# Re-banking of the second layer's support and edge projections, with earlier starts for tensor-engine work and a re-spaced vector prologue

A Trainium2 kernel in raw Bass, reviewed for correctness before it was run.

## The reference

~~~python
import numpy as np
import jax
import jax.numpy as jnp
def _softmax(x, axis=-1):
    return jax.nn.softmax(x, axis=axis)
def _gelu(x):
    return jax.nn.gelu(x, approximate=True)
def _silu(x):
    return jax.nn.silu(x)
def _sigmoid(x):
    return jax.nn.sigmoid(x)
def _layernorm(x, axis=-1, eps=1e-05):
    m = jnp.mean(x, axis=axis, keepdims=True)
    v = jnp.var(x, axis=axis, keepdims=True)
    return (x - m) / jnp.sqrt(v + eps)
def _scatter_add(tgt, idx, src, axis=0):
    return tgt.at[idx].add(src)
def _segment_sum(src, seg, n):
    return jax.ops.segment_sum(src, seg, n)
kernel_name = 'mk_adj_preln_d2_adj_r2_e0e623'
def setup_inputs(seed: int=0):
    np.random.seed(seed)
    _w = jnp.asarray
    def _rec_inputs():
        import jax
        import jax.numpy as jnp
        _gk = jax.random.key(seed)
        x = -0.0005963 + 1.001 * jax.random.normal(jax.random.fold_in(_gk, 1), (3327, 256), jnp.float32)
        _w = (1.0 + jnp.arange(3327, dtype=jnp.float32)) ** (-0.5)
        _w = _w / _w.mean()
        _pij = jnp.clip(0.00240457 * _w[:, None] * _w[None, :], 0.0, 1.0)
        _a = jax.random.uniform(jax.random.fold_in(_gk, 2), (3327, 3327)) < _pij
        _af = _a.astype(jnp.float32)
        adj = _af
        return (x, adj)
    x, adj = _rec_inputs()
    def _L0_gnn_setup():
        import jax, jax.numpy as jnp
        import numpy as np
        N = 3072
        D_IN = 256
        D_OUT = 256
        DENSITY = 0.005
        key = jax.random.key(seed)
        ks = jax.random.split(key, 12)
        x = jax.random.normal(ks[0], (N, D_IN), dtype=jnp.float32)
        adj_a = (jax.random.uniform(ks[1], (N, N)) < DENSITY).astype(jnp.float32)
        adj_b = (jax.random.uniform(ks[2], (N, N)) < DENSITY).astype(jnp.float32)
        W_sa = jax.random.normal(ks[3], (D_IN, D_OUT), dtype=jnp.float32) * (1.414 / np.sqrt(D_IN + D_OUT))
        a_sa = jax.random.normal(ks[4], (1, 2 * D_OUT), dtype=jnp.float32) * (1.414 / np.sqrt(1 + 2 * D_OUT))
        stdv = 1.0 / np.sqrt(D_OUT)
        W_gcnb = jax.random.uniform(ks[5], (D_IN, D_OUT), minval=-stdv, maxval=stdv, dtype=jnp.float32)
        b_gcnb = jax.random.uniform(ks[6], (D_OUT,), minval=-stdv, maxval=stdv, dtype=jnp.float32)
        s = 1.0 / np.sqrt(2 * D_IN)
        Wa = jax.random.uniform(ks[7], (1, 2 * D_IN), minval=-s, maxval=s, dtype=jnp.float32)
        ba = jax.random.uniform(ks[8], (1,), minval=-s, maxval=s, dtype=jnp.float32)
        Wb = jax.random.uniform(ks[9], (1, 2 * D_IN), minval=-s, maxval=s, dtype=jnp.float32)
        bb = jax.random.uniform(ks[10], (1,), minval=-s, maxval=s, dtype=jnp.float32)
        return {'x': x, 'adj_a': adj_a, 'adj_b': adj_b, 'W_sa': W_sa, 'a_sa': a_sa, 'W_gcnb': W_gcnb, 'b_gcnb': b_gcnb, 'Wa': Wa, 'ba': ba, 'Wb': Wb, 'bb': bb}
    _L0_gnn_all = _L0_gnn_setup()
    _L0_gnn_in = {k: v for k, v in _L0_gnn_all.items() if k in ('W_sa', 'a_sa', 'W_gcnb', 'b_gcnb', 'Wa', 'ba', 'Wb', 'bb')}
    del _L0_gnn_all
    def _L1_gnn_setup():
        import jax, jax.numpy as jnp
        import numpy as np
        N = 4096
        D_IN = 256
        D_OUT = 256
        NEG_BIG = -9000000000000000.0
        key = jax.random.key(seed)
        kx, ka, kw, kb, kn, ke = jax.random.split(key, 6)
        x = jax.random.normal(kx, (N, D_IN), dtype=jnp.float32)
        adj = (jax.random.uniform(ka, (N, N)) > 0.9).astype(jnp.float32)
        stdv = 1.0 / np.sqrt(D_OUT)
        weight = jax.random.uniform(kw, (D_IN, D_OUT), minval=-stdv, maxval=stdv, dtype=jnp.float32)
        bias = jax.random.uniform(kb, (D_OUT,), minval=-stdv, maxval=stdv, dtype=jnp.float32)
        node_w = jax.random.uniform(kn, (D_IN, 1), minval=-1.0, maxval=1.0, dtype=jnp.float32)
        stdv_e = 1.0 / np.sqrt(D_IN)
        edge_w = jax.random.uniform(ke, (D_IN, D_IN), minval=-stdv_e, maxval=stdv_e, dtype=jnp.float32)
        return {'x': x, 'adj': adj, 'weight': weight, 'bias': bias, 'node_w': node_w, 'edge_w': edge_w}
    _L1_gnn_all = _L1_gnn_setup()
    _L1_gnn_in = {k: v for k, v in _L1_gnn_all.items() if k in ('weight', 'bias', 'node_w', 'edge_w')}
    del _L1_gnn_all
    return {'x': x, 'adj': adj, 'L0_gnn_W_sa': _L0_gnn_in['W_sa'], 'L0_gnn_a_sa': _L0_gnn_in['a_sa'], 'L0_gnn_W_gcnb': _L0_gnn_in['W_gcnb'], 'L0_gnn_b_gcnb': _L0_gnn_in['b_gcnb'], 'L0_gnn_Wa': _L0_gnn_in['Wa'], 'L0_gnn_ba': _L0_gnn_in['ba'], 'L0_gnn_Wb': _L0_gnn_in['Wb'], 'L0_gnn_bb': _L0_gnn_in['bb'], 'L1_gnn_weight': _L1_gnn_in['weight'], 'L1_gnn_bias': _L1_gnn_in['bias'], 'L1_gnn_node_w': _L1_gnn_in['node_w'], 'L1_gnn_edge_w': _L1_gnn_in['edge_w']}
def reference(x, adj, L0_gnn_W_sa, L0_gnn_a_sa, L0_gnn_W_gcnb, L0_gnn_b_gcnb, L0_gnn_Wa, L0_gnn_ba, L0_gnn_Wb, L0_gnn_bb, L1_gnn_weight, L1_gnn_bias, L1_gnn_node_w, L1_gnn_edge_w):
    import jax
    import jax.numpy as jnp
    def _L0_gnn_ref(x, adj_a, adj_b, W_sa, a_sa, W_gcnb, b_gcnb, Wa, ba, Wb, bb):
        import jax, jax.numpy as jnp
        import numpy as np
        N = 3072
        D_IN = 256
        D_OUT = 256
        DENSITY = 0.005
        type_sum_a = adj_a @ x
        type_sum_b = adj_b @ x
        attn_a = jax.nn.sigmoid(jnp.concatenate([type_sum_a, x], axis=1) @ Wa.T + ba)
        attn_b = jax.nn.sigmoid(jnp.concatenate([type_sum_b, x], axis=1) @ Wb.T + bb)
        h = x @ W_sa
        Hd = h.shape[1]
        s_left = h @ a_sa[0, :Hd]
        s_right = h @ a_sa[0, Hd:]
        scores = s_left[:, None] + s_right[None, :]
        e = jnp.where(adj_a != 0, jnp.exp(-jax.nn.leaky_relu(scores, 0.01)), 0.0)
        attn = e / (jnp.sum(e, axis=1, keepdims=True) + 1e-05)
        x_a = attn @ h
        x_b = adj_b @ (x @ W_gcnb) + b_gcnb
        return jax.nn.sigmoid(attn_a * x_a + attn_b * x_b)
    def _L1_gnn_ref(x, adj, weight, bias, node_w, edge_w):
        import jax, jax.numpy as jnp
        import numpy as np
        N = 4096
        D_IN = 256
        D_OUT = 256
        NEG_BIG = -9000000000000000.0
        node_att = jax.nn.softmax(x @ node_w, axis=0)
        h = x @ edge_w
        e = h @ h.T
        e = jnp.where(adj > 0, e, NEG_BIG)
        edge_att = jax.nn.softmax(e, axis=1)
        combined_att = node_att * edge_att
        support = x @ weight
        output = adj * combined_att @ support
        return output + bias
    h = jnp.maximum(_layernorm(x, axis=-1), 0.0)
    x = x + _L0_gnn_ref(h, adj, adj, L0_gnn_W_sa, L0_gnn_a_sa, L0_gnn_W_gcnb, L0_gnn_b_gcnb, L0_gnn_Wa, L0_gnn_ba, L0_gnn_Wb, L0_gnn_bb)
    h = jnp.maximum(_layernorm(x, axis=-1), 0.0)
    x = x + _L1_gnn_ref(h, adj, L1_gnn_weight, L1_gnn_bias, L1_gnn_node_w, L1_gnn_edge_w)
    return x
_drawn_inputs = setup_inputs
def setup_inputs(seed=0):
    import zlib
    import numpy as np
    out = dict(_drawn_inputs(seed))
    spreads = {}
    factors = {'L0_gnn_a_sa': 8.0,
     'L0_gnn_b_gcnb': 8.0,
     'L0_gnn_Wa': 4.339,
     'L1_gnn_weight': 8.0,
     'L1_gnn_node_w': 8.0,
     'L1_gnn_edge_w': 8.0}
    for name, (base, spread) in spreads.items():
        noise = np.random.default_rng([zlib.crc32(name.encode()), seed]).standard_normal(out[name].shape)
        drawn = base * np.exp(spread * noise) if base else spread * noise
        out[name] = jnp.asarray(drawn.astype(out[name].dtype))
    for name, factor in factors.items():
        out[name] = (out[name] * factor).astype(out[name].dtype)
    return out
~~~

## The kernel before

This version passed the check below.

Parts that the change does not touch are left out, as marked.

~~~python
from contextlib import ExitStack
import concourse.bass as bass
from concourse import mybir
from concourse.alu_op_type import AluOpType as ALU
ACT = mybir.ActivationFunctionType
F32, F16, BF16, U32, I32 = mybir.dt.float32, mybir.dt.float16, mybir.dt.bfloat16, mybir.dt.uint32, mybir.dt.int32
X, XY = mybir.AxisListType.X, mybir.AxisListType.XY
P = 128
BANK = 512
H_SCALE = 16.0
W_TOP = 64.0
OUT_SCALE = 1.0 / 16.0
UNSCALE = 1.0 / (H_SCALE * W_TOP * OUT_SCALE)
G_SCALE = 1024.0
MASKED = 1.0e30
LN_EXP_SCALE = 8.317766166719343
EPS_LN, EPS_ATT = 1e-5, 1e-5
RSQRT_BITS = 1597463007.0
SA, GC, ED, WT, ND, SM = 0, 256, 512, 768, 1024, 1025
WCOLS = 1032
GROUPS = [(SA, 256), (GC, 256), (ED, 256), (WT, 256), (ND, 1), (SM, 6)]
SPLITS = [(ND, 7), (GC, 256), (SA, 256), (ED, 512)]
G_SA, G_GC, G_ED, G_WT, G_ND, G_SM = range(6)
U_R, U_L = SM + 4, SM + 5
def build(nc, x, adj, W_sa, a_sa, W_gcnb, b_gcnb, Wa, ba, Wb, bb, weight, bias, node_w, edge_w, out):
    N, D = x.shape
    KC = D // P
    T = -(-N // P)
    NP = T * P
    TAIL = N - (T - 1) * P
    assert D == 256 and T % 2 == 0 and 0 < TAIL < P
    CHUNKS = [(c, min(BANK, NP - c)) for c in range(0, NP, BANK)]
    NCH = len(CHUNKS)
    CV = D + 2
    BPB = BANK // P
    GROUPS_T = [(g, min(2 * BPB, T - g)) for g in range(0, T, 2 * BPB)]
    NG = len(GROUPS_T)
    X_PARTS = [(0, 6), (6, 6), (12, 6), (18, T - 18)]
    W_LOADS = 11
    RB = 4
    LOOPED = (T - RB) // RB * RB
    SUP = 4
    assert NG == 4
    assert NCH == 7
    PAIRS = T // 2
    SB = 4
    assert PAIRS % 2 == 1 and PAIRS > 2 * SB
    with ExitStack() as ctx:
        def sb(name, shape, dt=F32):
            return ctx.enter_context(nc.sbuf_tensor(name, shape, dt))
        def sem(name):
            return ctx.enter_context(nc.semaphore(name))
# ... lines 53 to 111 left out
        chain_t = chain[:, :, :].rearrange("p b (t i) -> p b t i", i=P)
        run_max = slb[:, 0:BANK]
        wall = chain[:, 0, 0:KC * WCOLS].rearrange("p (k c) -> p k c", k=KC)
        arow = chain[:, 1, 0:2 * D].rearrange("p (q c) -> p q c", q=2)
        scrap = chain[:, 1, 2 * D:4 * D].rearrange("p (q c) -> p q c", q=2)
        smr = chain[0:6, 1, :]
        def col(n):
            return cvec[:, n:n + 1]
        srmin, nmx, nmx_all, gbias, zmax, zmax_all, zsum, zsum_all, zinv, l1scale, lnb, fac, lowest = map(col, range(13))
        adj_turned = nc.dram_tensor("adj_turned", [T, P, NP], F16, kind="Internal").ap()
        sl_row = nc.dram_tensor("sl_row", [1, NP], F32, kind="Internal").ap()
        tb = [ctx.enter_context(nc.psum_tensor(f"turn{k}", [P, BANK], F32)) for k in range(4)]
        acc_a = [ctx.enter_context(nc.psum_tensor(f"acc_a{b}", [P, BANK], F32)) for b in range(2)]
        acc_b = [ctx.enter_context(nc.psum_tensor(f"acc_b{b}", [P, BANK], F32)) for b in range(2)]
        sc_bank, mx_bank, bc_bank = tb, acc_a[0], acc_a[1]
        edge_bank = [[acc_a[0], acc_a[1]], [tb[2], tb[3]]]
        y_bank, v_bank = tb, acc_a + acc_b
        tb16 = [bank[:, :].bitcast(F16) for bank in tb]
        pad_zero = sem("pad_zero")
        x_loaded = [sem(f"x_loaded{n}") for n in range(len(X_PARTS))]
        cast_ok = sem("cast_ok")
        w_pow2 = sem("w_pow2")
        w_loaded, b_loaded = sem("w_loaded"), sem("b_loaded")
        adj_ready = [sem(f"adj_ready{b}") for b in range(2)]
        adj_pad = sem("adj_pad")
        ident_ok = sem("ident_ok")
        pool_sum = sem("pool_sum")
        u_ok = sem("u_ok")
        w_amax = sem("w_amax")
        w_scaled, w_hi, w_split = sem("w_scaled"), sem("w_hi"), sem("w_split")
        dve = sem("dve")
# ... lines 143 to 204 left out
        adj_rows = adj[:, :]
        def split_product(pe, psum, parts_l, parts_r, start=True, stop=True):
            n = len(parts_l[0])
            for i, (a, c) in enumerate((a, c) for k in range(n) for a, c in
# ... lines 209 to 218 left out
        def _(sp):
# ... lines 220 to 238 left out
            load(2, 0)
            sp.wait_ge(small_out, NCH)
            sp.dma_start(sl_row[:, :], smr[5:6, :]).then_inc(sl_stored, 16)
            sp.wait_ge(sl_stored, 16)
            sp.dma_start(slb[:, :], sl_row[0, :].partition_broadcast(P)).then_inc(slb_ok, 16)
            sp.wait_ge(cast_ok, 2)
            load(3, 1)
# ... lines 246 to 275 left out
        def _(pool):
# ... lines 277 to 321 left out
            def make_mask(par):
                pool.wait_ge(raw_loaded[par], 16)
                nc.gpsimd.tensor_scalar(mask_all[par], raw[par], MASKED, -MASKED, ALU.mult, ALU.add).then_inc(mb_ok, 1)
            make_mask(0)
            pool.wait_ge(z_ok, T)
            nc.gpsimd.affine_select(out=nodes[:, T - 1:T], in_=nodes[:, T - 1:T], compare_op=ALU.is_gt,
                                    fill=-MASKED, base=TAIL, pattern=[[0, 1]], channel_multiplier=-1).then_inc(pool_sum, 1)
            pool.wait_ge(zmax_in, 1)
            nc.gpsimd.partition_all_reduce(zmax_all, zmax, P, bass.bass_isa.ReduceOp.max).then_inc(pool_sum, 1)
            pool.wait_ge(zexp_ok, 1)
            nc.gpsimd.partition_all_reduce(zsum_all, zsum, P, bass.bass_isa.ReduceOp.add).then_inc(pool_sum, 1)
            def low(t, u, par):
                pool.wait_ge(expd, t + 1)
                nc.gpsimd.tensor_tensor(num[:, u, 1], scores[par][:, :, u, :], num[:, u, 0], ALU.subtract).then_inc(p_lo, 1)
            make_mask(1)
            for u in range(2):
# ... lines 338 to 346 left out
        def _(act):
# ... lines 348 to 359 left out
            def high(layer, t, b):
                act.wait_ge(hn_turned, T * layer + t + 1)
                nc.scalar.activation(rows_t[:, 0, :, bass.ds(t * P, P)],
                                     tb[b][:, 0:D].rearrange("p (k n) -> p k n", k=KC), ACT.Relu).then_inc(rows_hi, 1)
            def small_row(k, c, w):
                act.wait_ge(small_mm, k + 1)
                nc.scalar.activation(smr[:, bass.ds(c, w)], acc_a[0][0:6, 0:w], ACT.Copy, scale=fac[0:6]).then_inc(small_out, 1)
            for t in range(BPB):
                high(0, t, t % RB)
# ... lines 369 to 380 left out
            def y_high(t, b):
                act.wait_ge(y_mm, t + 1)
                nc.scalar.activation(y_hi[:, bass.ds(t, 1), 0:D].squeeze(), y_bank[b][:, 0:D], ACT.Copy,
                                     scale=OUT_SCALE).then_inc(y_hi_ok, 1)
            with act.Fori(0, T // RB * RB - RB + 1, RB) as t0:
                for b in range(RB):
# ... lines 387 to 389 left out
            act.wait_ge(g_ok, 1)
            nc.scalar.activation(gcol[:, :], sm[:, :, 4], ACT.Exp, bias=gbias, scale=-0.01).then_inc(gcol_ok, 1)
            nc.scalar.activation(eps_col[:, :], sm[:, :, 5], ACT.Exp, bias=gbias, scale=0.01).then_inc(gcol_ok, 1)
            act.wait_ge(gcol_ok, 3)
            def v_high(t, b):
                act.wait_ge(v_mm, t + 1)
                nc.scalar.activation(v_hi[:, bass.ds(t, 1), 0:D].squeeze(), v_bank[b][:, 0:D], ACT.Copy,
                                     scale=tmp_t[:, bass.ds(t, 1)]).then_inc(v_hi_ok, 1)
            def gate_tanh(t, b):
                act.wait_ge(gate_in, t + 1)
                nc.scalar.activation(tg[:, b, :], gates[:, b, :], ACT.Tanh, scale=0.5).then_inc(gate_out, 1)
            def mix_tanh(t, b):
                act.wait_ge(mix_in, t + 1)
                nc.scalar.activation(act_out[:, b, :], mix[:, b, :], ACT.Tanh, scale=0.5).then_inc(mix_out, 1)
            def expo(t, b):
                act.wait_ge(relu_ok, t + 1)
                nc.scalar.activation(chain[:, b, :], chain[:, b, :], ACT.Exp, scale=-0.99).then_inc(exp_ok, 1)
            def turned(t, b, g, early=False):
                act.wait_ge(turn_mm, NG * t + g + 1)
# ... lines 409 to 413 left out
                nc.scalar.activation(adj_t[:, b, m:m + n].rearrange("p t i -> p (t i)"), tb16[g][:, 0:n * P],
                                     ACT.Copy).then_inc(turn_out, 1)
            def numer_high(t, b, early=False):
                act.wait_ge(mask_ok, t + 1)
                if not early:
                    act.wait_ge(v_done, t - 1)
                nc.scalar.activation(num[:, b, 0], chain_t[:, b], ACT.Copy).then_inc(num_hi, 1)
            for t in range(RB):
                v_high(t, t)
            for g in range(NG):
                turned(0, 0, g, True)
            def v_highs(start, end):
                with act.Fori(start, end - RB + 1, RB) as t0:
                    for b in range(RB):
                        v_high(t0 + b, b)
            v_highs(RB, 5 * RB)
            expo(0, 0)
            v_highs(5 * RB, T // RB * RB)
            for t in range(T // RB * RB, T):
                v_high(t, t % RB)
            for g in range(NG):
                turned(1, 1, g, True)
            numer_high(0, 0, True)
            expo(1, 1)
            numer_high(1, 1, True)
            with act.Fori(2, T - 1, 2) as t0:
                for b in range(2):
                    t = t0 + b
                    gate_tanh(t - 2, b)
                    expo(t, b)
                    turned(t, b, 0)
                    turned(t, b, 1)
                    mix_tanh(t - 2, b)
                    turned(t, b, 2)
                    turned(t, b, 3)
                    numer_high(t, b)
            gate_tanh(T - 2, 0)
            mix_tanh(T - 2, 0)
            act.wait_ge(v_done, T - 1)
            for t in range(RB):
                high(1, t, t)
            gate_tanh(T - 1, 1)
            mix_tanh(T - 1, 1)
            def support_high(t, b):
                act.wait_ge(supp_mm, t + 1)
                nc.scalar.activation(nodes[:, bass.ds(t, 1)], acc_b[b][:, D:D + 1], ACT.Copy, scale=fac).then_inc(z_ok, 1)
                nc.scalar.activation(s_hi[:, bass.ds(t, 1), 0:D].squeeze(), acc_b[b][:, 0:D], ACT.Copy,
                                     scale=OUT_SCALE).then_inc(supp_hi, 1)
            act.wait_ge(fac_ok, 2)
            with act.Fori(RB, T // RB * RB - RB + 1, RB) as t0:
                for b in range(RB):
                    high(1, t0 + b, b)
                    support_high(t0 + b - SUP, (b - SUP) % 2)
            for t in range(T // RB * RB, T + SUP):
                if t < T:
                    high(1, t, t % RB)
                support_high(t - SUP, (t - SUP) % 2)
            def edge_high(k, c, w, par):
                for m in range(KC):
                    act.wait_ge(edge_mm, KC * k + m + 1)
                    nc.scalar.activation(eh_t[0][:, m, bass.ds(c, w)], edge_bank[par][m][:, 0:w], ACT.Copy,
                                         scale=OUT_SCALE).then_inc(edge_hi, 1)
            with act.Fori(0, NCH - 2, 2) as k0:
                for par in range(2):
                    edge_high(k0 + par, (k0 + par) * BANK, BANK, par)
            edge_high(NCH - 1, *CHUNKS[-1], 0)
            act.wait_ge(zneg_ok, 1)
            nc.scalar.activation(nodes[:, :], nodes[:, :], ACT.Exp, bias=zmax_all, accum_out=zsum).then_inc(zexp_ok, 1)
            def make_mask(q, par):
                act.wait_ge(raw_loaded[par], 8 * (q - par) + 16)
                nc.scalar.activation(mask_all[par], raw[par], ACT.Identity, bias=lowest, scale=MASKED).then_inc(mb_ok, 1)
            def numer(t, u, par, first=False):
                act.wait_ge(sub_ok, t + 1)
                if not first:
                    act.wait_ge(o_mm, t - 1)
                nc.scalar.activation(num[:, u, 0], scores[par][:, :, u, :], ACT.Exp, bias=lnb,
                                     scale=l1scale).then_inc(p_hi, 1)
                act.wait_ge(p_hi, t + 1)
                nc.scalar.activation(scores[par][:, :, u, :], scores[par][:, :, u, :], ACT.Exp, bias=lnb,
                                     scale=l1scale).then_inc(expd, 1)
            def store(t):
                act.wait_ge(o_ok, t + 1)
                act.dma_start(out[bass.ds(t * P, P), :], xres[:, bass.ds(t, 1), :].squeeze()).then_inc(stored, 16)
            def pair(p, par, first=False, masks_left=True):
                numer(2 * p, 0, par, first)
# ... lines 499 to 516 left out
        def _(vec):
            count = [0]
            def step(ins):
                count[0] += 1
                ins.then_inc(dve, 1)
                vec.wait_ge(dve, count[0])
            def free(ins):
                count[0] += 1
                ins.then_inc(dve, 1)
            v = nc.vector
            v.memset(xres[96:P, T - 1, :], 0.0).then_inc(pad_zero, 1)
# ... lines 528 to 530 left out
            def x_stats(n):
                t, m = X_PARTS[n]
                vec.wait_ge(x_loaded[n], 16 if n + 1 < len(X_PARTS) else 32)
                for b in range(m):
                    v.bn_stats(stats[:, t + b, :], xres[:, t + b, :]).then_inc(st_ok, 1)
# ... lines 536 to 538 left out
            for k in range(KC):
                for q, c in ((1, U_R), (0, U_L)):
                    v.tensor_tensor_reduce(out=scrap[:, q], in0=wall[:, k, SA:SA + D], in1=arow[:, q, :], scale=1.0,
                                           scalar=0.0, op0=ALU.mult, op1=ALU.add, accum_out=wall[:, k, c:c + 1]).then_inc(u_ok, 1)
                vec.wait_ge(u_ok, 2 * (k + 1))
            for g, (c, w) in enumerate(GROUPS):
# ... lines 545 to 570 left out
            def norm(layer, t, b, first=False):
                if not first:
                    vec.wait_ge(hn_turned, T * layer + t - RB + 1)
                v.tensor_scalar(hn[layer][:, b, :], xres[:, bass.ds(t, 1), :].squeeze(), rstd[:, bass.ds(t, 1)],
                                shift[:, bass.ds(t, 1)], ALU.mult, ALU.add).then_inc(hn_done, 1)
            def rows_low(layer, t, b):
                vec.wait_ge(rows_hi, T * layer + t + 1)
                v.scalar_tensor_tensor(out=rows_t[:, 1, :, bass.ds(t * P, P)],
                                       in0=tb[b][:, 0:D].rearrange("p (k n) -> p k n", k=KC), scalar=0.0,
                                       in1=rows_t[:, 0, :, bass.ds(t * P, P)], op0=ALU.max,
                                       op1=ALU.subtract).then_inc(rows_lo, 1)
            vec.wait_ge(st_ok, T)
            norm_stats(0, T)
# ... lines 584 to 589 left out
            step(v.tensor_scalar(wscale[:, :], wscale[:, :], W_TOP, None, ALU.mult))
            v.nop().then_inc(w_pow2, 1)
            step(v.tensor_scalar(unsc[:, :], pow2[:, :], UNSCALE, None, ALU.mult))
            step(v.tensor_tensor(l1scale, unsc[:, G_ED:G_ED + 1], unsc[:, G_ED:G_ED + 1], ALU.mult))
            step(v.tensor_scalar(fac, unsc[:, G_SM:G_SM + 1], OUT_SCALE, None, ALU.mult))
            v.nop().then_inc(fac_ok, 1)
            with vec.Fori(0, LOOPED - RB + 1, RB) as t0:
                for b in range(RB):
# ... lines 598 to 606 left out
            step(v.tensor_scalar(nmx, srmin, -1.0, None, ALU.mult))
            v.nop().then_inc(nmx_ok, 1)
            def y_low(t, b):
                vec.wait_ge(y_hi_ok, t + 1)
                v.scalar_tensor_tensor(out=y_lo[:, bass.ds(t, 1), 0:D].squeeze(), in0=y_bank[b][:, 0:D],
                                       scalar=OUT_SCALE, in1=y_hi[:, bass.ds(t, 1), 0:D].squeeze(),
                                       op0=ALU.mult, op1=ALU.subtract).then_inc(y_lo_ok, 1)
            with vec.Fori(0, T // RB * RB - RB + 1, RB) as t0:
                for b in range(RB):
                    y_low(t0 + b, b)
            for t in range(T // RB * RB, T):
                y_low(t, t % RB)
            vec.wait_ge(pool_sum, 2)
            step(v.tensor_scalar(gbias, nmx_all, -0.01, None, ALU.mult))
            v.nop().then_inc(g_ok, 1)
            step(v.tensor_copy(srt[:, :], sm[:, :, 4]))
            step(v.tensor_scalar(sm[:, :, 0:2], sm[:, :, 0:2], wscale[:, G_SM:G_SM + 1], None, ALU.mult))
            step(v.tensor_copy(y_hi[:, :, D:D + 2], sm[:, :, 0:2]))
            step(v.tensor_tensor(y_lo[:, :, D:D + 2], sm[:, :, 0:2], y_hi[:, :, D:D + 2], ALU.subtract))
            v.nop().then_inc(cols_ok, 1)
            vec.wait_ge(gcol_ok, 2)
            step(v.tensor_scalar(tmp_t[:, :], gcol[:, :], OUT_SCALE, None, ALU.mult))
            v.nop().then_inc(gcol_ok, 1)
            def sums(t, b):
                v.tensor_tensor(chain_t[:, b], slb[:, bass.ds(t * P, P)].unsqueeze(1).broadcast_to([P, T, P]),
                                srt[:, :].unsqueeze(2).broadcast_to([P, T, P]), ALU.add).then_inc(sum_ok, 1)
            def relu(t, b):
                vec.wait_ge(sum_ok, t + 1)
                v.tensor_scalar(chain[:, b, :], chain[:, b, :], 0.0, None, ALU.max).then_inc(relu_ok, 1)
            def v_low(t, b):
                vec.wait_ge(v_hi_ok, t + 1)
                v.scalar_tensor_tensor(out=v_lo[:, bass.ds(t, 1), 0:D].squeeze(), in0=v_bank[b][:, 0:D],
                                       scalar=tmp_t[:, bass.ds(t, 1)], in1=v_hi[:, bass.ds(t, 1), 0:D].squeeze(),
                                       op0=ALU.mult, op1=ALU.subtract).then_inc(v_lo_ok, 1)
            def v_lows(start, end):
                with vec.Fori(start, end - RB + 1, RB) as t0:
                    for b in range(RB):
                        v_low(t0 + b, b)
            v_lows(0, 2 * RB)
            vec.wait_ge(slb_ok, 16)
            vec.wait_ge(w_split, len(SPLITS))
            sums(0, 0)
            v_lows(2 * RB, 4 * RB)
            relu(0, 0)
            v_lows(4 * RB, T // RB * RB)
            for t in range(T // RB * RB, T):
                v_low(t, t % RB)
            FIN = 9
            def finish_a(t, b):
                vec.wait_ge(v_done, t + 1)
                v.scalar_tensor_tensor(out=gates[:, b, :], in0=acc_a[b][:, D:D + 2], scalar=unsc[:, G_SM:G_SM + 1],
                                       in1=rab[:, bass.ds(t, 1), :].squeeze(), op0=ALU.mult, op1=ALU.add).then_inc(gate_in, 1)
                v.tensor_scalar(den[:, b, 0:1], acc_b[b][:, D:D + 1], eps_col[:, bass.ds(t, 1)], None,
                                ALU.add).then_inc(fin, 1)
                v.scalar_tensor_tensor(out=mix[:, b, :], in0=acc_a[b][:, 0:D], scalar=unsc[:, G_GC:G_GC + 1],
                                       in1=bg[:, :], op0=ALU.mult, op1=ALU.add).then_inc(fin, 1)
                vec.wait_ge(fin, FIN * t + 1)
                v.reciprocal(den[:, b, 1:2], den[:, b, 0:1]).then_inc(fin, 1)
            def finish_b(t, b):
                vec.wait_ge(gate_out, t + 1)
                v.tensor_scalar(tg[:, b, :], tg[:, b, :], 0.5, 0.5, ALU.mult, ALU.add).then_inc(fin, 1)
                vec.wait_ge(fin, FIN * t + 4)
                v.tensor_scalar(den[:, b, 2:3], tg[:, b, 0:1], den[:, b, 1:2], fac, ALU.mult, ALU.mult).then_inc(fin, 1)
                v.tensor_scalar(mix[:, b, :], mix[:, b, :], tg[:, b, 1:2], None, ALU.mult).then_inc(fin, 1)
                vec.wait_ge(fin, FIN * t + 6)
                v.scalar_tensor_tensor(out=mix[:, b, :], in0=acc_b[b][:, 0:D], scalar=den[:, b, 2:3],
                                       in1=mix[:, b, :], op0=ALU.mult, op1=ALU.add).then_inc(mix_in, 1)
            def finish_c(t, b):
                vec.wait_ge(mix_out, t + 1)
                v.tensor_scalar(act_out[:, b, :], act_out[:, b, :], 0.5, 0.5, ALU.mult, ALU.add).then_inc(fin, 1)
                vec.wait_ge(fin, FIN * t + 7)
                xt = xres[:, bass.ds(t, 1), :].squeeze()
                v.tensor_tensor(xt, act_out[:, b, :], xt, ALU.add).then_inc(fin, 1)
                vec.wait_ge(fin, FIN * t + 8)
                v.bn_stats(stats[:, bass.ds(t, 1), :].squeeze(), xt).then_inc(fin, 1)
            def attend(t, b, early=False):
                if not early:
# ... lines 684 to 694 left out
                vec.wait_ge(turn_out, NG * (t + 1))
                v.tensor_tensor(chain_t[:, b], chain_t[:, b], adj_t[:, b], ALU.mult).then_inc(mask_ok, 1)
            def columns():
                step(v.tensor_scalar(gcol[:, :], gcol[:, :], G_SCALE, None, ALU.mult))
                step(v.tensor_copy(v_hi[:, :, D], gcol[:, :]))
                step(v.tensor_tensor(v_lo[:, :, D], gcol[:, :], v_hi[:, :, D], ALU.subtract))
                v.nop().then_inc(cols_ok, 1)
            attend(0, 0, True)
            vec.wait_ge(b_loaded, 16 * 4)
# ... lines 704 to 717 left out
            finish_c(T - 2, 0)
            for t in range(RB, 2 * RB):
                norm(1, t, t % RB)
            vec.wait_ge(v_done, T)
            for t in range(RB):
                rows_low(1, t, t)
            finish_a(T - 1, 1)
            finish_b(T - 1, 1)
            finish_c(T - 1, 1)
            step(v.tensor_scalar(fac, unsc[:, G_ND:G_ND + 1], OUT_SCALE, None, ALU.mult))
            v.nop().then_inc(fac_ok, 1)
            v.memset(s_hi[:, :, D:CV], 1.0).then_inc(ones_ok, 1)
            v.memset(s_lo[:, :, D:CV], 0.0).then_inc(ones_ok, 1)
            def support_low(t, b):
                vec.wait_ge(supp_hi, t + 1)
                v.scalar_tensor_tensor(out=s_lo[:, bass.ds(t, 1), 0:D].squeeze(), in0=acc_b[b][:, 0:D],
                                       scalar=OUT_SCALE, in1=s_hi[:, bass.ds(t, 1), 0:D].squeeze(),
                                       op0=ALU.mult, op1=ALU.subtract).then_inc(supp_lo, 1)
            def rows_and_support(start, end):
                with vec.Fori(start, end - RB + 1, RB) as t0:
                    for b in range(RB):
                        rows_low(1, t0 + b, b)
                        norm(1, t0 + b + RB, b)
                        support_low(t0 + b - SUP, (b - SUP) % 2)
            rows_and_support(RB, 2 * RB)
            vec.wait_ge(fin, FIN * T)
            steps = norm_steps(T - 2, T)
            for t in range(2 * RB, 4 * RB):
                rows_low(1, t, t % RB)
                norm(1, t + RB, t % RB)
                next(steps, None)
# ... lines 749 to 758 left out
            def edge_low(k, c, w, par):
                for m in range(KC):
                    vec.wait_ge(edge_hi, KC * k + m + 1)
                    v.scalar_tensor_tensor(out=eh_t[1][:, m, bass.ds(c, w)], in0=edge_bank[par][m][:, 0:w],
                                           scalar=OUT_SCALE, in1=eh_t[0][:, m, bass.ds(c, w)], op0=ALU.mult,
                                           op1=ALU.subtract).then_inc(edge_lo, 1)
            with vec.Fori(0, NCH - 2, 2) as k0:
                for par in range(2):
# ... lines 767 to 769 left out
            step(v.tensor_reduce(zmax, nodes[:, :], X, ALU.max))
            v.nop().then_inc(zmax_in, 1)
            vec.wait_ge(pool_sum, 4)
            step(v.tensor_scalar(zmax_all, zmax_all, -1.0, None, ALU.mult))
            v.nop().then_inc(zneg_ok, 1)
            vec.wait_ge(pool_sum, 5)
            step(v.reciprocal(zinv, zsum_all))
            step(v.tensor_scalar(nodes[:, :], nodes[:, :], zinv, unsc[:, G_WT:G_WT + 1], ALU.mult, ALU.mult))
            F1 = 3
            def scan(p, par, c, first=False):
# ... lines 780 to 784 left out
                v.tensor_tensor(scores[par][:, 2 * c:2 * c + 2],
                                sc_bank[c % SB][:, :].rearrange("p (m u i) -> p m u i", u=2, i=P),
                                masks[par][:, 2 * c:2 * c + 2], ALU.add).then_inc(scan_ok, 1)
            def top(p, par):
                vec.wait_ge(mxt_mm, p + 1)
                v.tensor_reduce(negm[:, par, :], mx_bank[:, :].rearrange("p (u n) -> p u n", u=2), X, ALU.max,
                                negate=True).then_inc(negm_ok, 1)
            def off(p, par, u):
                vec.wait_ge(bc_mm, p + 1)
                v.tensor_tensor(scores[par][:, :, u, :], scores[par][:, :, u, :],
                                bc_bank[:, u * P:(u + 1) * P].unsqueeze(1).broadcast_to([P, T, P]), ALU.add).then_inc(sub_ok, 1)
            def biggest(p, par, c, first=False):
                vec.wait_ge(scan_ok, PAIRS * p + c + 1)
# ... lines 798 to 801 left out
                chunk = [scores[par][:, 2 * n:2 * n + 2].rearrange("p m u i -> p (m u i)") for n in (0, c)]
                v.tensor_tensor(run_max, chunk[0] if c == 1 else run_max, chunk[1], ALU.max).then_inc(mx_ok, 1)
            def keep(par, u):
                v.tensor_scalar(den[:, u, 3:4], negm[:, par, u:u + 1], 0.5 * MASKED, None, ALU.is_lt).then_inc(keep_ok, 1)
            def finish(t, b):
                vec.wait_ge(o_mm, t + 1)
                v.reciprocal(den[:, b, 0:1], acc_b[b][:, D:D + 1]).then_inc(fin1, 1)
                vec.wait_ge(fin1, F1 * t + 1)
                vec.wait_ge(keep_ok, t + 1)
# ... lines 811 to 814 left out
                v.scalar_tensor_tensor(out=mix[:, b, :], in0=acc_b[b][:, 0:D], scalar=den[:, b, 1:2], in1=xt,
                                       op0=ALU.mult, op1=ALU.add).then_inc(fin1, 1)
                vec.wait_ge(fin1, F1 * t + 3)
                v.tensor_tensor(xt, mix[:, b, :], bw[:, :], ALU.add).then_inc(o_ok, 1)
            def pair(p, par, first=False, last=False):
                for c in range(PAIRS):
# ... lines 821 to 855 left out
        def _(pe):
            pe.wait_ge(ident_ok, 3)
            def lhs(t):
                return [[rows_t[:, q, k, bass.ds(t * P, P)] for k in range(KC)] for q in range(2)]
            def wcols(c, w):
                return [[m[:, k, c:c + w] for k in range(KC)] for m in (whi, wlo)]
            def row_turn(layer, t, b, first=False):
# ... lines 863 to 868 left out
            def small_rows(k, c, w, first=False):
                pe.wait_ge(rows_lo, k * BPB + min(BPB, w // P))
                if not first:
                    pe.wait_ge(small_out, k)
                split_product(pe, acc_a[0][0:6, 0:w], wcols(SM, 6),
                              [[rows_t[:, q, j, bass.ds(c, w)] for j in range(KC)] for q in range(2)]).then_inc(small_mm, 1)
            for t in range(BPB):
                row_turn(0, t, t % RB, t < RB)
# ... lines 877 to 888 left out
            def project(t, bank, c, done, read, first=False):
                if not first:
                    pe.wait_ge(read, t - RB + 1)
                split_product(pe, bank[:, 0:D], lhs(t), wcols(c, D)).then_inc(done, 1)
            def project_rest(banks, c, done, read):
                with pe.Fori(RB, T // RB * RB - RB + 1, RB) as t0:
# ... lines 895 to 899 left out
            for t in range(RB):
                project(t, y_bank[t], GC, y_mm, y_lo_ok, True)
            pe.wait_ge(small_out, NCH)
            for t in range(T):
                tr = nc.tensor.transpose(acc_b[0][:, t * 8:t * 8 + 6], smr[:, t * P:(t + 1) * P], ident[0:6, 0:6])
# ... lines 905 to 939 left out
            def tile0(t, b, last=False):
                pe.wait_ge(mix_in, t - 1)
                for g in range(NG):
                    if not last:
# ... lines 944 to 953 left out
            for g in range(NG):
                turn(1, g)
            pe.wait_ge(cols_ok, 1)
            pe.wait_ge(v_lo_ok, T)
            for b in range(2):
                for g in range(NG):
                    gather(b, b, g)
            pe.wait_ge(cols_ok, 2)
            attend(0, 0)
            for g in range(NG):
                turn(2, g)
            attend(1, 1)
            with pe.Fori(2, T - 3, 2) as t0:
                for b in range(2):
                    tile0(t0 + b, b)
            tile0(T - 2, 0)
            tile0(T - 1, 1, last=True)
            def support(t, b, first=False):
                pe.wait_ge(rows_lo, T + t + 1)
                if not first:
                    pe.wait_ge(supp_lo, t - 1)
                split_product(pe, acc_b[b][:, 0:D + 1], lhs(t), wcols(WT, D + 1)).then_inc(supp_mm, 1)
            for t in range(RB, 2 * RB):
                row_turn(1, t, t % RB)
            pe.wait_ge(w_split, len(SPLITS))
            pe.wait_ge(mix_in, T)
            for t in range(RB):
                support(t, t % 2, t < 2)
            with pe.Fori(2 * RB, T // RB * RB - RB + 1, RB) as t0:
                for b in range(RB):
                    row_turn(1, t0 + b, b)
                    support(t0 + b - RB, b % 2)
            for t in range(T // RB * RB, T + RB):
                if t < T:
                    row_turn(1, t, t % RB)
                support(t - RB, t % 2)
            def edge(k, c, w, par, first=False):
                for m in range(KC):
                    if not first:
                        pe.wait_ge(edge_lo, KC * (k - 2) + m + 1)
                    split_product(pe, edge_bank[par][m][:, 0:w], wcols(ED + m * P, P),
                                  [[rows_t[:, q, j, bass.ds(c, w)] for j in range(KC)] for q in range(2)]).then_inc(edge_mm, 1)
            edge(0, 0, BANK, 0, first=True)
            edge(1, BANK, BANK, 1, first=True)
            with pe.Fori(2, NCH - 2, 2) as k0:
                for par in range(2):
                    edge(k0 + par, (k0 + par) * BANK, BANK, par)
            edge(NCH - 1, *CHUNKS[-1], 0)
            pe.wait_ge(edge_lo, KC * NCH)
            pe.wait_ge(supp_lo, T)
            pe.wait_ge(ones_ok, 2)
            def score(p, c, first=False):
                if c >= SB or not first:
                    pe.wait_ge(scan_ok, PAIRS * p + c - SB + 1 if c >= SB else PAIRS * p - PAIRS + max(range(c, PAIRS, SB)) + 1)
                for n in range(2):
                    m = 2 * c + n
                    mm = split_product(pe, sc_bank[c % SB][:, n * 2 * P:(n + 1) * 2 * P],
                                       [[eh_t[q][:, j, m * P:(m + 1) * P] for j in range(KC)] for q in range(2)],
                                       [[eh_t[q][:, j, bass.ds(p * 2 * P, 2 * P)] for j in range(KC)] for q in range(2)])
                mm.then_inc(sc_mm, 1)
            def turn_max(p, first=False):
                pe.wait_ge(mx_ok, (PAIRS - 1) * (p + 1))
                if not first:
                    pe.wait_ge(negm_ok, p)
                for n in range(2):
                    for u in range(2):
# ... lines 1020 to 1030 left out
            ROW_STEPS = [(0, s, m) for m in range(T) for s in (s_hi, s_lo)] + [(1, s_hi, m) for m in range(T)]
# ... lines 1032 to 1048 left out
            def pair(p, par, first=False, second=False, last=False):
                for c in range(PAIRS):
                    if not last:
                        score(p + 1, c)
                    a, z = 12 * c, 12 * (c + 1)
                    if a < 3 * T and not first:
                        rows_out(p - 1, 1, a, min(z, 3 * T), second)
                    if c == 0:
                        turn_max(p, first)
                    if c == 1:
                        spread_max(p, par, first)
                    if z > 3 * T and not last:
                        rows_out(p, 0, max(a - 3 * T, 0), z - 3 * T, first)
            F1 = 3
            for c in range(PAIRS):
                score(0, c, True)
            pair(0, 0, first=True)
            pair(1, 1, second=True)
            with pe.Fori(2, PAIRS - 2, 2) as p0:
                for n in range(2):
                    pair(p0 + n, n)
            pair(PAIRS - 1, 0, last=True)
            rows_out(PAIRS - 1, 0, 0, 2 * T)
            rows_out(PAIRS - 1, 1, 0, 2 * T)
            rows_out(PAIRS - 1, 0, 2 * T, 3 * T)
            rows_out(PAIRS - 1, 1, 2 * T, 3 * T, final=True)
_INS = ['x', 'adj', 'L0_gnn_W_sa', 'L0_gnn_a_sa', 'L0_gnn_W_gcnb', 'L0_gnn_b_gcnb', 'L0_gnn_Wa', 'L0_gnn_ba',
        'L0_gnn_Wb', 'L0_gnn_bb', 'L1_gnn_weight', 'L1_gnn_bias', 'L1_gnn_node_w', 'L1_gnn_edge_w']
def kernel(**inputs):
    import numpy as _np
    import concourse.bacc as _bacc
    from concourse import mybir as _mybir
# ... lines 1081 to 1083 left out
    for name in _INS:
        a = _np.ascontiguousarray(inputs[name])
        arrays[f"in_{name}"] = a
        args.append(nc.dram_tensor(f"in_{name}", a.shape, _mybir.dt.from_np(a.dtype), kind="ExternalInput").ap())
    out = nc.dram_tensor("out_x", inputs['x'].shape, _mybir.dt.float32, kind="ExternalOutput").ap()
# ... lines 1089 to 1092 left out
~~~

## The change

The change shortens stalls around the boundary between the two layers. Support projections move to `acc_a[0]` and `acc_b[0]`, so they can start while the last attention tile is still being finished in the odd banks, and the edge projections start in `tb[2]` and `tb[3]`. First scores begin once edge chunks 0 to 5 are drained, instead of after the whole edge phase. On the vector engine the small column work and the first score sums are spread between batches of `v_lows`, so that the tensor and scalar engines are fed more evenly.

~~~diff
--- before.py
+++ after.py
@@ -123,9 +123,10 @@
         tb = [ctx.enter_context(nc.psum_tensor(f"turn{k}", [P, BANK], F32)) for k in range(4)]
         acc_a = [ctx.enter_context(nc.psum_tensor(f"acc_a{b}", [P, BANK], F32)) for b in range(2)]
         acc_b = [ctx.enter_context(nc.psum_tensor(f"acc_b{b}", [P, BANK], F32)) for b in range(2)]
         sc_bank, mx_bank, bc_bank = tb, acc_a[0], acc_a[1]
-        edge_bank = [[acc_a[0], acc_a[1]], [tb[2], tb[3]]]
+        edge_bank = [[tb[2], tb[3]], [acc_a[0], acc_a[1]]]
+        supp_bank = [acc_a[0], acc_b[0]]
         y_bank, v_bank = tb, acc_a + acc_b
         tb16 = [bank[:, :].bitcast(F16) for bank in tb]
         pad_zero = sem("pad_zero")
         x_loaded = [sem(f"x_loaded{n}") for n in range(len(X_PARTS))]
@@ -425,13 +426,12 @@
             def v_highs(start, end):
                 with act.Fori(start, end - RB + 1, RB) as t0:
                     for b in range(RB):
                         v_high(t0 + b, b)
-            v_highs(RB, 5 * RB)
-            expo(0, 0)
-            v_highs(5 * RB, T // RB * RB)
+            v_highs(RB, T // RB * RB)
             for t in range(T // RB * RB, T):
                 v_high(t, t % RB)
+            expo(0, 0)
             for g in range(NG):
                 turned(1, 1, g, True)
             numer_high(0, 0, True)
             expo(1, 1)
@@ -455,10 +455,10 @@
             gate_tanh(T - 1, 1)
             mix_tanh(T - 1, 1)
             def support_high(t, b):
                 act.wait_ge(supp_mm, t + 1)
-                nc.scalar.activation(nodes[:, bass.ds(t, 1)], acc_b[b][:, D:D + 1], ACT.Copy, scale=fac).then_inc(z_ok, 1)
-                nc.scalar.activation(s_hi[:, bass.ds(t, 1), 0:D].squeeze(), acc_b[b][:, 0:D], ACT.Copy,
+                nc.scalar.activation(nodes[:, bass.ds(t, 1)], supp_bank[b][:, D:D + 1], ACT.Copy, scale=fac).then_inc(z_ok, 1)
+                nc.scalar.activation(s_hi[:, bass.ds(t, 1), 0:D].squeeze(), supp_bank[b][:, 0:D], ACT.Copy,
                                      scale=OUT_SCALE).then_inc(supp_hi, 1)
             act.wait_ge(fac_ok, 2)
             with act.Fori(RB, T // RB * RB - RB + 1, RB) as t0:
                 for b in range(RB):
@@ -618,19 +618,16 @@
                 y_low(t, t % RB)
             vec.wait_ge(pool_sum, 2)
             step(v.tensor_scalar(gbias, nmx_all, -0.01, None, ALU.mult))
             v.nop().then_inc(g_ok, 1)
-            step(v.tensor_copy(srt[:, :], sm[:, :, 4]))
-            step(v.tensor_scalar(sm[:, :, 0:2], sm[:, :, 0:2], wscale[:, G_SM:G_SM + 1], None, ALU.mult))
-            step(v.tensor_copy(y_hi[:, :, D:D + 2], sm[:, :, 0:2]))
-            step(v.tensor_tensor(y_lo[:, :, D:D + 2], sm[:, :, 0:2], y_hi[:, :, D:D + 2], ALU.subtract))
-            v.nop().then_inc(cols_ok, 1)
             vec.wait_ge(gcol_ok, 2)
             step(v.tensor_scalar(tmp_t[:, :], gcol[:, :], OUT_SCALE, None, ALU.mult))
             v.nop().then_inc(gcol_ok, 1)
-            def sums(t, b):
-                v.tensor_tensor(chain_t[:, b], slb[:, bass.ds(t * P, P)].unsqueeze(1).broadcast_to([P, T, P]),
-                                srt[:, :].unsqueeze(2).broadcast_to([P, T, P]), ALU.add).then_inc(sum_ok, 1)
+            def sums(t, b, m=0, n=T):
+                ins = v.tensor_tensor(chain_t[:, b, m:m + n], slb[:, bass.ds(t * P, P)].unsqueeze(1).broadcast_to([P, n, P]),
+                                      srt[:, m:m + n].unsqueeze(2).broadcast_to([P, n, P]), ALU.add)
+                if m + n == T:
+                    ins.then_inc(sum_ok, 1)
             def relu(t, b):
                 vec.wait_ge(sum_ok, t + 1)
                 v.tensor_scalar(chain[:, b, :], chain[:, b, :], 0.0, None, ALU.max).then_inc(relu_ok, 1)
             def v_low(t, b):
@@ -642,14 +639,22 @@
                 with vec.Fori(start, end - RB + 1, RB) as t0:
                     for b in range(RB):
                         v_low(t0 + b, b)
             v_lows(0, 2 * RB)
+            step(v.tensor_copy(srt[:, :], sm[:, :, 4]))
+            step(v.tensor_scalar(sm[:, :, 0:2], sm[:, :, 0:2], wscale[:, G_SM:G_SM + 1], None, ALU.mult))
+            step(v.tensor_copy(y_hi[:, :, D:D + 2], sm[:, :, 0:2]))
+            step(v.tensor_tensor(y_lo[:, :, D:D + 2], sm[:, :, 0:2], y_hi[:, :, D:D + 2], ALU.subtract))
+            v.nop().then_inc(cols_ok, 1)
+            v_lows(2 * RB, 3 * RB)
             vec.wait_ge(slb_ok, 16)
             vec.wait_ge(w_split, len(SPLITS))
-            sums(0, 0)
-            v_lows(2 * RB, 4 * RB)
+            sums(0, 0, 0, T // 2)
+            v_lows(3 * RB, 4 * RB)
+            sums(0, 0, T // 2, T // 2)
+            v_lows(4 * RB, 5 * RB)
             relu(0, 0)
-            v_lows(4 * RB, T // RB * RB)
+            v_lows(5 * RB, T // RB * RB)
             for t in range(T // RB * RB, T):
                 v_low(t, t % RB)
             FIN = 9
             def finish_a(t, b):
@@ -729,9 +734,9 @@
             v.memset(s_hi[:, :, D:CV], 1.0).then_inc(ones_ok, 1)
             v.memset(s_lo[:, :, D:CV], 0.0).then_inc(ones_ok, 1)
             def support_low(t, b):
                 vec.wait_ge(supp_hi, t + 1)
-                v.scalar_tensor_tensor(out=s_lo[:, bass.ds(t, 1), 0:D].squeeze(), in0=acc_b[b][:, 0:D],
+                v.scalar_tensor_tensor(out=s_lo[:, bass.ds(t, 1), 0:D].squeeze(), in0=supp_bank[b][:, 0:D],
                                        scalar=OUT_SCALE, in1=s_hi[:, bass.ds(t, 1), 0:D].squeeze(),
                                        op0=ALU.mult, op1=ALU.subtract).then_inc(supp_lo, 1)
             def rows_and_support(start, end):
                 with vec.Fori(start, end - RB + 1, RB) as t0:
@@ -971,13 +976,13 @@
             def support(t, b, first=False):
                 pe.wait_ge(rows_lo, T + t + 1)
                 if not first:
                     pe.wait_ge(supp_lo, t - 1)
-                split_product(pe, acc_b[b][:, 0:D + 1], lhs(t), wcols(WT, D + 1)).then_inc(supp_mm, 1)
+                split_product(pe, supp_bank[b][:, 0:D + 1], lhs(t), wcols(WT, D + 1)).then_inc(supp_mm, 1)
             for t in range(RB, 2 * RB):
                 row_turn(1, t, t % RB)
             pe.wait_ge(w_split, len(SPLITS))
-            pe.wait_ge(mix_in, T)
+            pe.wait_ge(mix_in, T - 1)
             for t in range(RB):
                 support(t, t % 2, t < 2)
             with pe.Fori(2 * RB, T // RB * RB - RB + 1, RB) as t0:
                 for b in range(RB):
@@ -993,16 +998,15 @@
                         pe.wait_ge(edge_lo, KC * (k - 2) + m + 1)
                     split_product(pe, edge_bank[par][m][:, 0:w], wcols(ED + m * P, P),
                                   [[rows_t[:, q, j, bass.ds(c, w)] for j in range(KC)] for q in range(2)]).then_inc(edge_mm, 1)
             edge(0, 0, BANK, 0, first=True)
+            pe.wait_ge(supp_lo, T)
+            pe.wait_ge(mix_in, T)
             edge(1, BANK, BANK, 1, first=True)
             with pe.Fori(2, NCH - 2, 2) as k0:
                 for par in range(2):
                     edge(k0 + par, (k0 + par) * BANK, BANK, par)
             edge(NCH - 1, *CHUNKS[-1], 0)
-            pe.wait_ge(edge_lo, KC * NCH)
-            pe.wait_ge(supp_lo, T)
-            pe.wait_ge(ones_ok, 2)
             def score(p, c, first=False):
                 if c >= SB or not first:
                     pe.wait_ge(scan_ok, PAIRS * p + c - SB + 1 if c >= SB else PAIRS * p - PAIRS + max(range(c, PAIRS, SB)) + 1)
                 for n in range(2):
@@ -1060,9 +1064,11 @@
                     if z > 3 * T and not last:
                         rows_out(p, 0, max(a - 3 * T, 0), z - 3 * T, first)
             F1 = 3
             for c in range(PAIRS):
+                pe.wait_ge(edge_lo, KC * ((2 * c + 1) // BPB + 1) if c else KC * (NCH - 1))
                 score(0, c, True)
+            pe.wait_ge(ones_ok, 2)
             pair(0, 0, first=True)
             pair(1, 1, second=True)
             with pe.Fori(2, PAIRS - 2, 2) as p0:
                 for n in range(2):
~~~

## The check

The check is the build for the chip, then a run in the instruction-level simulator with its race detector on. The run must end, and the outputs must be finite and agree with the reference within bounds. The ways it can end:

A. it passes
B. a data race: two accesses to the same memory (SBUF, PSUM or DRAM) that nothing orders, a PSUM bank conflict among them
C. a semaphore race: a wait that different increments can meet, or an increment or clear that is not ordered with a wait and can change what the wait sees
D. deadlock or hang: instructions wait on each other for ever, whether the build finds the cycle, the simulator stops, or the run times out
E. NaN or inf turns up in an output or on the way
F. wrong values: finite, but they differ from the reference by more than the check allows
G. a read of memory that was never written or still holds another tile's data, or an access out of bounds
H. the build refuses the kernel: no space, an operand or instruction that the hardware rules do not allow, or a check of the builder such as low-precision accumulation
I. the chip stops the program with an error

## The review, before the run

Sizes: N = 3327, so T = 26, NCH = 7 (last chunk 256 wide), PAIRS = 13, KC = 2, SB = 4, BPB = 4.

**Support banks: safe.** `pe.wait_ge(mix_in, T - 1)` covers tiles 0 to 24. Tile 24 is the last user of `acc_a[0]` and `acc_b[0]`, and tile 25 uses the odd banks. `finish_b` raises `mix_in` after its `fin` waits, so the `acc_a[0]` reads are finished too. Reuse two trips later is held by `pe.wait_ge(supp_lo, t - 1)`. The ACT and DVE readers both use `supp_bank[b]` with the same parity.

**First edges: safe.** `edge(0)` writes `tb[2]` and `tb[3]`, last used by row turns 22 and 23. `support(25)` has already waited for `rows_lo` 2T, which implies both readers are done. `edge(1)` writes `acc_a[0]` and `acc_a[1]` after `supp_lo` T and `mix_in` T. Later edges wait for `edge_lo` of chunk k-2, which has the same parity and banks.

**Vector prologue: safe.**
- Both halves of `sums` cover 13 blocks, and only the second raises `sum_ok`. Engine order covers the first half, and `relu` waits for the count of 1.
- `w_split` and `slb_ok` are still waited on before `chain[:, 0]` is overwritten.
- `cols_ok` now follows `v_lows(0, 2 * RB)`. In the lines shown, PE waits for it only after the value projections are issued, so no cycle appears.
- `expo(0, 0)` moves after all `v_highs`. `relu(0, 0)` needs v tiles only up to 19, so ACT and DVE cannot block each other.

**Score operands: safe.** Score c reads chunk 0 and blocks 2c and 2c+1. `KC * ((2 * c + 1) // BPB + 1)` covers those chunks, reaching 14 at c = 12.

**Score destinations: not safe.** The new per-score wait accounts for what a score reads, but not for the bank it writes.
- `sc_bank` is `tb`, so `score(0, 2)` writes `tb[2]` and `score(0, 3)` writes `tb[3]`.
- The parity swap puts the last edge, `edge(NCH - 1, *CHUNKS[-1], 0)`, in those same two banks. Its readers are `edge_high` on ACT and `edge_low` on DVE for k = 6, which raise `edge_lo` to 13 and 14.
- The waits before the scores are 12 at c = 0 (`KC * (NCH - 1)`), 2 at c = 1, 4 at c = 2 and 4 at c = 3.
- With `first=True` and c < SB, `score` takes no `scan_ok` wait. The first such wait is at c = 4.

PE has therefore learned only that chunk 5 was drained when it overwrites `tb[2]` and `tb[3]`. Nothing orders the chunk 6 reads by ACT or DVE before those writes.

The threshold 12 would fit the old layout. There chunk 5 was the last user of `tb[2]` and `tb[3]`, and chunk 6 lived in `acc_a`. The old code also waited for `KC * NCH` before any score. A wait of 13 before c = 2 and 14 before c = 3, or 14 before both, would close the gap.

By estimate the two earlier scores are 24 matmuls of 256 columns, about 2.6 µs warm. The chunk 6 drains should finish inside that, so values could well come out right. That spacing is not synchronisation. The Trainium skill's PSUM page says accesses by different engines must be guarded per bank and quadrant, and that collisions raise an error and corrupt data. A detector that follows semaphore order should report PE writes against ACT or DVE reads of `tb[2]`.

**Later banks: safe.** `mx_bank` and `bc_bank` are first used after `mx_ok`, which follows every `edge_low` on DVE. `rows_out` uses `acc_b` after `supp_lo` T, `mix_in` T and `ones_ok` 2.

Least trusted place: the `edge_lo` threshold at c = 2 and c = 3 of the initial score loop.

A 0.15, B 0.78, C 0.02, D 0.02, E 0.005, F 0.015, G 0.005, H 0.004, I 0.001

Forecast: B.

## The result

The version failed with a data race.

~~~text
PsumBankConflict: PSUM bank conflict (core 0): PE WRITE(turn2) and the earlier Activation READ(turn2) both use PSUM bank 2, partitions 0-31, and nothing orders them: the earlier instruction is Activation instruction #397 and engine PE is only synchronized with Activation instructions through #396. Two engines may not access one 2048-byte PSUM bank within the same 32-partition quadrant at the same time, reads included and whether or not their bytes overlap (here partitions 0-127 on Activation and 0-127 on PE): the bank is one single-ported RAM per partition and the hardware does not arbitrate. On trn2 the NEFF runs to completion and NRT reports TRAINIUM_NC_ERROR_TYPE_PSUM_COLLISION (NRT_EXEC_COMPLETED_WITH_ERR, code 1004), a colliding read can return corrupted data and a colliding Activation or DVE write is mostly dropped; measured for every pairing of a PE write, an Activation read or write and a DVE read or write in one block, clean across quadrants and across banks. Order the two with a semaphore wait, or put them on different banks. (neuron-cc's scheduler fences such pairs, in a pass concourse does not run; Tile serializes the accesses to each PSUM bank.)
Prior Instruction I-877 : ACT Activation wait:S[edge_mm]>=13 out=[dt.float16@yv_set+16488:[[26832, 128], [1, 256]]] in=[dt.float32@turn2_set:[[512, 128], [1, 256]], 0, 0.0625, 0] func=ActivationFunctionType.Copy  update:S[edge_hi]++1
Current Instruction I-4803 :  PE Matmult wait:S[edge_lo]>=4 out=[dt.float32@turn2_set:[[512, 128], [1, 256]]] in=[dt.float16@yv_set+13416:[[26832, 128], [1, 256]], dt.float16@yv_set+13928:[[26832, 128], [1, 128]]] start_tensor_calc=True stop_tensor_calc=False tile_size=(128, 128) tile_position=(0, 0) 
~~~

## The repair

A later version passed the same check. Against the failing version:

~~~diff
--- before.py
+++ after.py
@@ -1059,19 +1059,19 @@
                         rows_out(p - 1, 1, a, min(z, 3 * T), second)
                     if c == 0:
                         turn_max(p, first)
                     if c == 1:
                         spread_max(p, par, first)
                     if z > 3 * T and not last:
                         rows_out(p, 0, max(a - 3 * T, 0), z - 3 * T, first)
             F1 = 3
             for c in range(PAIRS):
-                pe.wait_ge(edge_lo, KC * ((2 * c + 1) // BPB + 1) if c else KC * (NCH - 1))
+                pe.wait_ge(edge_lo, KC if c < 2 else KC * NCH)
                 score(0, c, True)
             pe.wait_ge(ones_ok, 2)
             pair(0, 0, first=True)
             pair(1, 1, second=True)
             with pe.Fori(2, PAIRS - 2, 2) as p0:
                 for n in range(2):
                     pair(p0 + n, n)
             pair(PAIRS - 1, 0, last=True)
             rows_out(PAIRS - 1, 0, 0, 2 * T)
~~~

## Why

**The fault.** Two edits meet. The first swaps the edge banks:

`edge_bank = [[tb[2], tb[3]], [acc_a[0], acc_a[1]]]`

The second replaces the full wait `pe.wait_ge(edge_lo, KC * NCH)`, which stood before every score, with one per score of the first pair:

`pe.wait_ge(edge_lo, KC * ((2 * c + 1) // BPB + 1) if c else KC * (NCH - 1))`

NCH is 7, so the last edge chunk is k = 6. `edge(NCH - 1, *CHUNKS[-1], 0)` gives it parity 0, which now means `tb[2]` and `tb[3]`. The scores use `sc_bank`, which is `tb`, so `score(0, 2)` writes `tb[2]` and `score(0, 3)` writes `tb[3]`.

With KC = 2 and BPB = 4 the new waits are 12, 2, 4 and 4 for c = 0 to 3. The vector-engine reads of chunk 6, each of which waits for the matching scalar read, raise `edge_lo` to 13 and 14. In `score` the `scan_ok` wait is skipped when c < SB and `first` is true, so no other wait covers the bank. From c = 1 on, the thresholds follow only the chunk that a score reads.

**The message.**
- The prior instruction waits for `S[edge_mm]>=13`. That is `KC * k + m + 1` with k = 6 and m = 0, so it is `edge_high` reading `tb[2]` on the scalar engine.
- The current instruction waits for `S[edge_lo]>=4` and writes turn2. Of the two scores with that wait, c = 2 is the one on `tb[2]`. Its 128-wide operand starts 512 elements after the 256-wide one, which is m = 4 = 2c.
- The tensor engine's strongest earlier wait on `edge_lo` is 12. The twelfth `edge_lo` comes after `edge_hi` 12, which is chunk 5, m = 1. The next scalar read is chunk 6, m = 0. This agrees with "only synchronized with Activation instructions through #396", with the read being #397.

The old code needed no more than it had. Chunk 6 lay in `acc_a`, chunk 5 was the last in `tb[2]` and `tb[3]`, and the wait for 14 came before all scores. By the arithmetic either of these two edits alone, made to the old code, would have been free of this conflict: the swap with the old wait keeps the chunk 6 reads and the first scores ordered, and the new waits with the old banks leave them on different banks (not run).

**The repair.** One line changes:

`pe.wait_ge(edge_lo, KC if c < 2 else KC * NCH)`

The value 14 before c = 2 is the cure. The vector engine raises 14 after both its chunk 6 reads, and the second of them waits for `edge_hi` 14, so the scalar reads are finished too. Both banks are drained before they are written, so this is real ordering. It also covers every operand chunk that the later scores read.

The value 2 for c = 0 and c = 1 (lowered from 12 at c = 0, unchanged at c = 1) has nothing to do with the fault. These scores read chunk 0 and write `tb[0]` and `tb[1]`, which no edge uses. `edge(6)` has already waited for 9 and 10, so the 2 is met anyway.

The repair leaves `supp_bank`, the `mix_in` threshold of T - 1, the split `sums`, and the moved `expo`, `cols_ok` and `ones_ok` lines as they were, and that version passed. They did not cause this failure.

**Not settled.** The tool stopped at the first conflict. By the code the vector read of `tb[2]`, and both readers of `tb[3]` against `score(0, 3)`, were equally unordered, but no run shows them. Nor does any run show whether values would have been wrong.

## On a chip

It could do harm on a chip: the Trainium skill's PSUM page and the tool message both say that a tensor-engine write meeting another engine's read in one bank and quadrant raises an error (status 1004) and can corrupt the read. By the code, the score write also covers the same 256 columns that chunk 6 is read from, so a write that came early would replace edge products not yet read. Whether the two would meet in time in this kernel is not shown.

## The review in hindsight

The review was right, in letter and in place. The step that decided it was to check each first score for the bank it writes as well as for what it reads: "The new per-score wait accounts for what a score reads, but not for the bank it writes." It then placed chunk 6 in `tb[2]` and `tb[3]` by parity, listed the waits as 12, 2, 4 and 4, and set them against the 13 and 14 that the chunk 6 readers raise. The run names the same bank, the same wait of 4, and a scalar read one past the last one synchronised.

It also checked that `scan_ok` gives no cover for c < SB, which closed the one other way out. The second of its two suggested cures, 14 before both scores, is what the repair does.

One weak spot is the side estimate of "24 matmuls of 256 columns". It rests on six products per `split_product`, and the lines that fix that number are left out. Nothing in the verdict depended on it.

## What to carry to other kernels

When one full wait is split into a threshold per use, work out two numbers for each use: the one that makes its operands ready, and the one that frees the buffer or bank it writes. If both are counts of one semaphore, the wait must be at least the larger; if they are on different semaphores, both waits are needed unless one implies the other.
When two alternating banks swap parity, find again which trip is the last user of each bank; with an odd number of trips, counted from 0, the last one falls on parity 0.
Reads of PSUM by another engine count as users: the next tensor-engine write to that bank and quadrant must wait for all of them, on every engine that reads it.
